# A change to a kernel

A Trainium2 kernel in raw Bass. Each change is traced through the code before it is run; then its result is given, and at the end why.

## The reference

~~~python
import numpy as np
import jax
import jax.numpy as jnp
def _softmax(x, axis=-1):
    return jax.nn.softmax(x, axis=axis)
def _gelu(x):
    return jax.nn.gelu(x, approximate=True)
def _silu(x):
    return jax.nn.silu(x)
def _sigmoid(x):
    return jax.nn.sigmoid(x)
def _layernorm(x, axis=-1, eps=1e-05):
    m = jnp.mean(x, axis=axis, keepdims=True)
    v = jnp.var(x, axis=axis, keepdims=True)
    return (x - m) / jnp.sqrt(v + eps)
def _scatter_add(tgt, idx, src, axis=0):
    return tgt.at[idx].add(src)
def _segment_sum(src, seg, n):
    return jax.ops.segment_sum(src, seg, n)
kernel_name = 'mk_cond_resid_d1_seqx_r2_4806c4'
def setup_inputs(seed: int=0):
    np.random.seed(seed)
    _w = jnp.asarray
    def _rec_inputs():
        import jax
        import jax.numpy as jnp
        _rk = jax.random.key(seed)
        x = 0.000341 + 1 * jax.random.normal(jax.random.fold_in(_rk, 1), (4, 1024, 512), jnp.float32)
        _lenS = 1024 - jax.random.randint(jax.random.fold_in(_rk, 7), (4,), 0, max(1, 1024 // 4) + 1, jnp.int32)
        _lenS2 = 1024 - jax.random.randint(jax.random.fold_in(_rk, 8), (4,), 0, max(1, 1024 // 4) + 1, jnp.int32)
        cond_512 = -0.003599 + 1.01223 * jax.random.normal(jax.random.fold_in(_rk, 11), (4, 256), jnp.float32)
        return (x, cond_512)
    x, cond_512 = _rec_inputs()
    def _L0_cond_setup():
        import jax, jax.numpy as jnp
        import numpy as np
        B, L, D = (8, 1024, 512)
        key = jax.random.key(seed)
        k0, k1, k2, k3 = jax.random.split(key, 4)
        hidden0 = jax.random.normal(k0, (B, D // 2), dtype=jnp.float32)
        hidden1 = jax.random.normal(k1, (B, D // 2), dtype=jnp.float32)
        x = jax.random.normal(k2, (B, L, D), dtype=jnp.float32)
        W = jax.random.normal(k3, (3 * D, D), dtype=jnp.float32) * (1.0 / np.sqrt(3 * D))
        b = jnp.zeros((D,), dtype=jnp.float32)
        return {'hidden0': hidden0, 'hidden1': hidden1, 'x': x, 'W': W, 'b': b}
    _L0_cond_all = _L0_cond_setup()
    _L0_cond_in = {k: v for k, v in _L0_cond_all.items() if k in ('W', 'b')}
    del _L0_cond_all
    return {'x': x, 'cond_512': cond_512, 'L0_cond_W': _L0_cond_in['W'], 'L0_cond_b': _L0_cond_in['b']}
def reference(x, cond_512, L0_cond_W, L0_cond_b):
    import jax
    import jax.numpy as jnp
    def _L0_cond_ref(hidden0, hidden1, x, W, b):
        import jax, jax.numpy as jnp
        import numpy as np
        B, L, D = (8, 1024, 512)
        hidden = jnp.concatenate([hidden0, hidden1], axis=-1)
        x_mean = jnp.mean(x, axis=1, keepdims=True)
        ones_L = jnp.ones((1, L, 1), dtype=x.dtype)
        fused = jnp.concatenate([x, x_mean * ones_L, hidden[:, None, :] * ones_L], axis=-1)
        relation = jax.nn.relu(jnp.einsum('bld,do->blo', fused, W) + b)
        return relation
    x = x + _L0_cond_ref(cond_512, cond_512, x, L0_cond_W, L0_cond_b)
    return x
_drawn_inputs = setup_inputs
def setup_inputs(seed=0):
    import zlib
    import numpy as np
    out = dict(_drawn_inputs(seed))
    spreads = {'L0_cond_b': (0.0, 0.1)}
    factors = {}
    for name, (base, spread) in spreads.items():
        noise = np.random.default_rng([zlib.crc32(name.encode()), seed]).standard_normal(out[name].shape)
        drawn = base * np.exp(spread * noise) if base else spread * noise
        out[name] = jnp.asarray(drawn.astype(out[name].dtype))
    for name, factor in factors.items():
        out[name] = (out[name] * factor).astype(out[name].dtype)
    return out
~~~

## The kernel

This version passes the check below.

~~~python
from contextlib import ExitStack
import concourse.bass as bass
from concourse import mybir
F32 = mybir.dt.float32
F32R = mybir.dt.float32r
BF16 = mybir.dt.bfloat16
ALU = mybir.AluOpType
ACT = mybir.ActivationFunctionType
P = 128
Q = 32
NQ = P // Q
NL = 512
HL = NL // 2
LB = NL // Q
XT_BANKS = 2
Y_BANKS = 4
SLOTS = 4
RELU_RING = 8
BACK_RING = 4
WARM = 14
def build(nc, x, cond, w, bvec, out):
    B, L, D = x.shape
    C = cond.shape[1]
    NK = D // P
    H = L // NL
    G = B * H
    CK = C // P
    LAST = G - 1
    assert D == NK * P and D == NQ * NK * Q and H == 2 and w.shape == (3 * D, D) and 2 * C == D
    assert NK % XT_BANKS == 0 and NK == Y_BANKS == BACK_RING and RELU_RING == H * NK
    pieces = [(0, l, HL, k) for l in (0, HL) for k in range(NK)]
    pieces += [(g, 0, NL, k) for g in range(1, G) for k in range(NK)]
    def pieces_to(g):
        return NK * g + NK * (g > 0 if isinstance(g, int) else 1)
    tiles = [(g, 0, NL, t) for g in range(LAST) for t in range(NK)]
    tiles += [(LAST, l, HL, t) for l in (0, HL) for t in range(NK)]
    def steps_of_x(n, ahead):
        return 1 if SLOTS <= tiles[n][0] + ahead < G else 0
    xv = x.rearrange("b (h lb lm) (j e) -> (b h) j lm lb e", h=H, lm=Q, j=NQ)
    ov = out.rearrange("b (h lb lm) (j e) -> (b h) j lm lb e", h=H, lm=Q, j=NQ)
    wv = w[0:2 * D, :].rearrange("(s j k m) o -> s j m k o", s=2, j=NQ, m=Q)
    w3v = w[2 * D:3 * D, :].rearrange("(r p k) o -> r p k o", r=2, k=CK)
    cv = cond.rearrange("b (p k) -> p b k", k=CK)
    def by_tile(rows):
        return rows.rearrange("p (j t m) -> p t j m", j=NQ, t=NK)
    def as_tiles(rows):
        return rows.rearrange("p t (j m) -> p t j m", j=NQ)
    with ExitStack() as ctx:
        def sb(name, shape, dt=F32):
            return ctx.enter_context(nc.sbuf_tensor(name, shape, dt))
        def psum(name, shape):
            return ctx.enter_context(nc.psum_tensor(name, shape, F32))
        def sem(name):
            return ctx.enter_context(nc.semaphore(name))
        xa = sb("xa", [P, G, LB, P])
        w1 = sb("w1", [P, NK, D])
        w2 = sb("w2", [P, NK, D])
        w3 = sb("w3", [P, 2, CK, D])
        w3sum = sb("w3sum", [P, CK, D])
        w2x = sb("w2x", [P, D])
        ones = sb("ones", [P, P])
        w1h = sb("w1h", [P, NK, NK, P], F32R)
        w1l = sb("w1l", [P, NK, NK, P], F32R)
        xh = sb("xh", [P, SLOTS, NK, NL], F32R)
        xl = sb("xl", [P, SLOTS, NK, NL], F32R)
        relu_t = sb("relu_t", [P, RELU_RING, NL])
        back = sb("back", [P, BACK_RING, LB, Q])
        cond_c = sb("cond_c", [P, B, CK])
        cond_t = sb("cond_t", [P, CK, NQ, Q])
        b_row = sb("b_row", [P, D])
        xsum = sb("xsum", [P, G + 1, NK])
        bsum = sb("bsum", [P, NK])
        const_row = sb("const_row", [P, P])
        bias_row = sb("bias_row", [P, P])
        bias = sb("bias", [P, B, NK, Q])
        warm = sb("warm", [P, NL], BF16)
        act_warm = sb("act_warm", [P, 1])
        ps_xt = psum("ps_xt", [P, XT_BANKS, NL])
        ps_y = psum("ps_y", [P, Y_BANKS, NL])
        ps_const = psum("ps_const", [P, D])
        ps_mean = psum("ps_mean", [P, D])
        x0_landed = [sem(f"x0_landed{h}") for h in range(2)]
        x_landed = [sem(f"x_landed{h}") for h in range(H)]
        w1_landed = [sem(f"w1_landed{k}") for k in range(2)]
        w1_q23_landed = [sem(f"w1_q23_landed{k}") for k in range(2)]
        w2_landed, w3_landed, small_landed = sem("w2_landed"), sem("w3_landed"), sem("small_landed")
        stored = sem("stored")
        warm_zeroed, cond_zeroed, ones_set = sem("warm_zeroed"), sem("cond_zeroed"), sem("ones_set")
        w1h_ready, w1l_ready, w3_added = sem("w1h_ready"), sem("w1l_ready"), sem("w3_added")
        cond_spread, const_summed, const_ready = sem("cond_spread"), sem("const_summed"), sem("const_ready")
        halves_summed, bsum_ready = sem("halves_summed"), sem("bsum_ready")
        w2x_step = sem("w2x_step")
        mean_done, bias_summed, bias_ready = sem("mean_done"), sem("bias_summed"), sem("bias_ready")
        xt_ready, xh_ready, xl_ready = sem("xt_ready"), sem("xh_ready"), sem("xl_ready")
        y_ready, y_saved, relu_done = sem("y_ready"), sem("y_saved"), sem("relu_done")
        turned_back, added = sem("turned_back"), sem("added")
        def load_x0(eng, half):
            lbs = slice(half * LB // 2, (half + 1) * LB // 2)
            for j in range(NQ):
                eng.dma_start(xa[Q * j:Q * j + Q, 0, lbs], xv[0, j, :, lbs]).then_inc(x0_landed[half], 16)
        def load_w1(eng, half, quadrants, landed):
            ks = slice(half * NK // 2, (half + 1) * NK // 2)
            for j in quadrants:
                eng.dma_start(w1[Q * j:Q * j + Q, ks], wv[0, j, :, ks]).then_inc(landed[half], 16)
        block = ctx.enter_context(nc.Block())
        @block.sync
        def _(sp):
            def load_x(g, h):
                for j in range(NQ):
                    sp.dma_start(xa[Q * j:Q * j + Q, g], xv[g, j]).then_inc(x_landed[h], 16)
            load_x0(sp, 0)
            load_w1(sp, 1, range(0, 2), w1_landed)
            load_x0(sp, 1)
            load_x(1, 1)
            sp.dma_start(cond_c[:], cv).then_inc(small_landed, 16)
            sp.dma_start(b_row[:], bvec.partition_broadcast(P)).then_inc(small_landed, 16)
            for j in range(NQ):
                sp.dma_start(w2[Q * j:Q * j + Q], wv[1, j]).then_inc(w2_landed, 16)
            for r in range(2):
                sp.dma_start(w3[:, r], w3v[r]).then_inc(w3_landed, 16)
            load_x(2, 0)
            with sp.Fori(1, B - 1) as b:
                sp.wait_ge(x_landed[1], 16 * NQ * b)
                load_x(H * b + 1, 1)
                sp.wait_ge(x_landed[0], 16 * NQ * b)
                load_x(H * b + 2, 0)
            sp.wait_ge(x_landed[1], 16 * NQ * (B - 1))
            load_x(LAST, 1)
            with sp.Fori(0, LAST) as g:
                sp.wait_ge(added, NK * g + NK)
                for j in range(NQ):
                    sp.dma_start(ov[g, j], xa[Q * j:Q * j + Q, g]).then_inc(stored, 16)
            for half in range(2):
                sp.wait_ge(added, NK * (LAST + half + 1))
                lbs = slice(half * LB // 2, (half + 1) * LB // 2)
                for j in range(NQ):
                    sp.dma_start(ov[LAST, j, :, lbs], xa[Q * j:Q * j + Q, LAST, lbs]).then_inc(stored, 16)
            sp.wait_ge(stored, 16 * NQ * (G + 1))
        @block.gpsimd
        def _(pool):
            load_w1(pool, 0, range(2, NQ), w1_q23_landed)
            load_w1(pool, 1, range(2, NQ), w1_q23_landed)
            nc.gpsimd.memset(cond_t[:], 0.0).then_inc(cond_zeroed, 1)
            for k in range(NK):
                pool.wait_ge(w1_landed[k // 2], 16 * NQ // 2)
                pool.wait_ge(w1_q23_landed[k // 2], 16 * NQ // 2)
                pool.wait_ge(w1h_ready, k + 1)
                nc.gpsimd.tensor_tensor(as_tiles(w1l[:, k]), by_tile(w1[:, k]), as_tiles(w1h[:, k]),
                                        ALU.subtract).then_inc(w1l_ready, 1)
            def residual(g, t, n, lbs=slice(0, LB)):
                pool.wait_ge(turned_back, n)
                rows = xa[:, g, lbs, Q * t:Q * t + Q]
                nc.gpsimd.tensor_tensor(rows, rows, back[:, t, 0:lbs.stop - lbs.start], ALU.add).then_inc(added, 1)
            pool.wait_ge(small_landed, 16 * 2)
            pool.wait_ge(cond_zeroed, 1)
            for j in range(NQ):
                nc.gpsimd.tensor_copy(cond_t[:, :, j, 0:B], cond_c[:].rearrange("p b k -> p k b")).then_inc(cond_spread, 1)
            pool.wait_ge(w3_landed, 16 * 2)
            nc.gpsimd.tensor_tensor(w3sum[:], w3[:, 0], w3[:, 1], ALU.add).then_inc(w3_added, 1)
            with pool.Fori(0, LAST) as g:
                for t in range(NK):
                    residual(g, t, NK * g + t + 1)
            for n, (g, l, nl, t) in enumerate(tiles):
                if g == LAST:
                    residual(g, t, n + 1, slice(l // Q, (l + nl) // Q))
        @block.scalar
        def _(act):
            load_w1(act, 0, range(0, 2), w1_landed)
            act.wait_ge(ones_set, 1)
            nc.scalar.activation(act_warm[:], ones[:, 0:1], ACT.Relu)
            def w1_high(k):
                act.wait_ge(w1_landed[k // 2], 16 * NQ // 2)
                act.wait_ge(w1_q23_landed[k // 2], 16 * NQ // 2)
                nc.scalar.activation(as_tiles(w1h[:, k]), by_tile(w1[:, k]), ACT.Copy).then_inc(w1h_ready, 1)
            def x_high(n):
                g, l, nl, k = pieces[n]
                part = g + 1 if g else l // HL
                act.wait_ge(xt_ready, n + 1)
                nc.scalar.activation(xh[:, g % SLOTS, k, l:l + nl], ps_xt[:, n % XT_BANKS, 0:nl], ACT.Copy,
                                     accum_out=xsum[:, part, k:k + 1]).then_inc(xh_ready, 1)
            def save(n):
                act.wait_ge(y_ready, n + 1)
                nc.scalar.activation(relu_t[:, n % RELU_RING], ps_y[:, n], ACT.Copy).then_inc(y_saved, 1)
            def relu(n):
                g, l, nl, t = tiles[n]
                products, slot = ps_y[:, t, l:l + nl], n % RELU_RING
                if g == 0:
                    act.wait_ge(y_saved, n + 1)
                    products = relu_t[:, slot]
                else:
                    act.wait_ge(y_ready, n + 1)
                    if n >= RELU_RING:
                        act.wait_ge(turned_back, n + 1 - RELU_RING)
                if n % (H * NK) == 0 and l == 0:
                    act.wait_ge(bias_ready, g // H + 1)
                nc.scalar.activation(relu_t[:, slot, 0:nl], products, ACT.Relu,
                                     bias=bias[:, g // H, t, g // H:g // H + 1]).then_inc(relu_done, 1)
            for k in range(NK):
                x_high(k)
                w1_high(k)
            n_x = pieces_to(H) + 1
            for n in range(NK, n_x):
                if n == pieces_to(H) - 1:
                    save(0)
                if n == n_x - 1:
                    for t in range(1, NK):
                        save(t)
                x_high(n)
            for n in range(len(tiles)):
                early = n < pieces_to(SLOTS) - pieces_to(H)
                if early and n != 1:
                    x_high(n_x)
                    n_x += 1
                relu(n)
                for _n in range(steps_of_x(n, 2)):
                    x_high(n_x)
                    n_x += 1
        @block.vector
        def _(dve):
            def turn_x(n):
                g, l, nl, k = pieces[n]
                if k == 0:
                    if g == 0:
                        dve.wait_ge(x0_landed[l // HL], 16 * NQ)
                    else:
                        dve.wait_ge(x_landed[g % H], 16 * NQ * ((g + 1) // H))
                if n >= XT_BANKS:
                    dve.wait_ge(xl_ready, n + 1 - XT_BANKS)
                nc.vector.transpose(ps_xt[:, n % XT_BANKS, 0:nl],
                                    xa[:, g, l // Q:(l + nl) // Q, Q * k:Q * k + Q]).then_inc(xt_ready, 1)
            def x_low(n):
                g, l, nl, k = pieces[n]
                dve.wait_ge(xh_ready, n + 1)
                nc.vector.tensor_tensor(xl[:, g % SLOTS, k, l:l + nl], ps_xt[:, n % XT_BANKS, 0:nl],
                                        xh[:, g % SLOTS, k, l:l + nl], ALU.subtract).then_inc(xl_ready, 1)
            def turn_back(n):
                g, l, nl, t = tiles[n]
                dve.wait_ge(relu_done, n + 1)
                if n >= BACK_RING:
                    dve.wait_ge(added, n + 1 - BACK_RING)
                nc.vector.transpose(back[:, t, 0:nl // Q], relu_t[:, n % RELU_RING, 0:nl].rearrange("p (lb om) -> p lb om", om=Q)
                                    ).then_inc(turned_back, 1)
            def mean_terms(b):
                if b == 0:
                    nc.vector.tensor_tensor(xsum[:, 1], xsum[:, 0], xsum[:, 1], ALU.add).then_inc(halves_summed, 1)
                    dve.wait_ge(w2_landed, 16 * NQ)
                    dve.wait_ge(halves_summed, 1)
                else:
                    dve.wait_ge(mean_done, b)
                    dve.wait_ge(w2x_step, NK * b)
                nc.vector.tensor_tensor(bsum[:], xsum[:, H * b + 1], xsum[:, H * b + 2], ALU.add).then_inc(bsum_ready, 1)
                dve.wait_ge(bsum_ready, b + 1)
                nc.vector.tensor_scalar(w2x[:], w2[:, 0], bsum[:, 0:1], None, ALU.mult).then_inc(w2x_step, 1)
                for k in range(1, NK):
                    dve.wait_ge(w2x_step, NK * b + k)
                    nc.vector.scalar_tensor_tensor(out=w2x[:], in0=w2[:, k], scalar=bsum[:, k:k + 1], in1=w2x[:],
                                                   op0=ALU.mult, op1=ALU.add).then_inc(w2x_step, 1)
            def sum_bias(b):
                dve.wait_ge(mean_done, b + 1)
                for j in range(NQ):
                    rows, cols = slice(Q * j, Q * j + Q), slice(P * j, P * j + P)
                    nc.vector.scalar_tensor_tensor(out=bias_row[rows], in0=ps_mean[rows, cols], scalar=1.0 / L, in1=const_row[rows],
                                                   op0=ALU.mult, op1=ALU.add).then_inc(bias_summed, 1)
                dve.wait_ge(bias_summed, NQ * (b + 1))
                nc.vector.transpose(bias[:, b], bias_row[:].rearrange("p (t b) -> p t b", b=Q)).then_inc(bias_ready, 1)
            def turn_and_split(first, end):
                for n in range(first, end):
                    early = n + 1 < end and pieces[n + 1][3] > 0
                    if early:
                        turn_x(n + 1)
                    x_low(n)
                    if n + 1 < end and not early:
                        turn_x(n + 1)
            nc.vector.memset(warm[:], 0.0).then_inc(warm_zeroed, 1)
            nc.vector.memset(ones[:], 1.0).then_inc(ones_set, 1)
            turn_x(0)
            turn_and_split(0, pieces_to(H))
            mean_terms(0)
            n_x = pieces_to(H)
            turn_x(n_x)
            turn_and_split(n_x, n_x + 1)
            dve.wait_ge(const_summed, 1)
            dve.wait_ge(small_landed, 16 * 2)
            for j in range(NQ):
                rows, cols = slice(Q * j, Q * j + Q), slice(P * j, P * j + P)
                nc.vector.tensor_tensor(const_row[rows], ps_const[rows, cols], b_row[rows, cols], ALU.add).then_inc(const_ready, 1)
            dve.wait_ge(const_ready, NQ)
            sum_bias(0)
            turn_x(n_x + 1)
            turn_and_split(n_x + 1, pieces_to(SLOTS))
            mean_terms(1)
            n_x = pieces_to(SLOTS)
            for n, (g, l, nl, t) in enumerate(tiles):
                if t == 0 and g % H == H - 1 and g < LAST:
                    sum_bias(g // H + 1)
                turn_back(n)
                for _n in range(steps_of_x(n, 3)):
                    if t == 0:
                        turn_x(n_x)
                    if t < NK - 1:
                        turn_x(n_x + 1)
                    x_low(n_x)
                    n_x += 1
                if g + SLOTS - 1 < G and g > 0 and g % H == 0 and t == NK - 1:
                    mean_terms(g // H + 1)
        @block.tensor
        def _(pe):
            pe.wait_ge(warm_zeroed, 1)
            for _n in range(WARM):
                nc.tensor.matmul(ps_mean[:], warm[:, 0:P], warm[:], start=True, stop=True)
            def mm(t, ls, lhs, rhs, start=False, stop=False):
                return nc.tensor.matmul(ps_y[:, t, ls], lhs, rhs, start=start, stop=stop, skip_group_check=True)
            def product(slot, k, t, ls=slice(0, NL)):
                mm(t, ls, w1h[:, k, t], xh[:, slot, k, ls], start=(k == 0))
                mm(t, ls, w1h[:, k, t], xl[:, slot, k, ls])
                return mm(t, ls, w1l[:, k, t], xh[:, slot, k, ls], stop=(k == NK - 1))
            def tile(g, slot, t):
                for k in range(NK):
                    if t == 0:
                        pe.wait_ge(xl_ready, pieces_to(g) + k + 1)
                    last = product(slot, k, t)
                last.then_inc(y_ready, 1)
            def mean_bias(b):
                pe.wait_ge(w2x_step, NK * b + NK)
                nc.tensor.matmul(ps_mean[:], ones[:], w2x[:], start=True, stop=True).then_inc(mean_done, 1)
            for half in range(2):
                ls = slice(half * HL, (half + 1) * HL)
                for k in range(NK):
                    pe.wait_ge(xl_ready, NK * half + k + 1)
                    if half == 0:
                        pe.wait_ge(w1h_ready, k + 1)
                    for t in range(NK):
                        mm(t, ls, w1h[:, k, t], xh[:, 0, k, ls], start=(half == 0 and k == 0))
                        mm(t, ls, w1h[:, k, t], xl[:, 0, k, ls])
            for t in range(NK):
                for k in range(NK):
                    if t == 0:
                        pe.wait_ge(w1l_ready, k + 1)
                    last = mm(t, slice(0, NL), w1l[:, k, t], xh[:, 0, k], stop=(k == NK - 1))
                last.then_inc(y_ready, 1)
            for t in range(NK):
                pe.wait_ge(y_saved, t + 1)
                tile(1, 1, t)
                if t == 0:
                    pe.wait_ge(cond_spread, NQ)
                    pe.wait_ge(w3_added, 1)
                    for k in range(CK):
                        last = nc.tensor.matmul(ps_const[:], cond_t[:, k].rearrange("p j b -> p (j b)"), w3sum[:, k],
                                                start=(k == 0), stop=(k == CK - 1))
                    last.then_inc(const_summed, 1)
                    mean_bias(0)
            def even_group(b):
                for t in range(NK):
                    pe.wait_ge(relu_done, NK * (H * b - 1) + t + 1)
                    tile(H * b, (H * b) % SLOTS, t)
                    if t == 2:
                        pe.wait_ge(bias_ready, b)
                        mean_bias(b)
            with pe.Fori(1, B - 1) as b:
                even_group(b)
                for t in range(NK):
                    pe.wait_ge(relu_done, NK * H * b + t + 1)
                    tile(H * b + 1, (H * b + 1) % SLOTS, t)
            even_group(B - 1)
            for n, (g, l, nl, t) in enumerate(tiles):
                if g == LAST:
                    pe.wait_ge(relu_done, n + 1 - Y_BANKS)
                    for k in range(NK):
                        if n == NK * LAST:
                            pe.wait_ge(xl_ready, pieces_to(g) + k + 1)
                        last = product(g % SLOTS, k, t, slice(l, l + nl))
                    last.then_inc(y_ready, 1)
_INS = ['x', 'cond_512', 'L0_cond_W', 'L0_cond_b']
_OUTS = [((4, 1024, 512), 'float32')]
def kernel(**inputs):
    import numpy as _np
    import concourse.bacc as _bacc
    from concourse import mybir as _mybir
    from concourse.bass_utils import run_bass_kernel_spmd as _run
    nc = _bacc.Bacc("TRN2", target_bir_lowering=False, num_devices=1)
    arrays, args = {}, []
    for name in _INS:
        a = _np.ascontiguousarray(inputs[name])
        arrays[f"in_{name}_dram"] = a
        args.append(nc.dram_tensor(f"in_{name}_dram", a.shape, _mybir.dt.from_np(a.dtype), kind="ExternalInput").ap())
    for i, (shape, dtype) in enumerate(_OUTS):
        dt = _mybir.dt.from_np(_np.dtype(dtype))
        args.append(nc.dram_tensor(f"out_{i}_dram", shape, dt, kind="ExternalOutput").ap())
    build(nc, *args)
    r = _run(nc, [arrays], core_ids=[0])
    return r.results[0]["out_0_dram"]
~~~

## The check

Each version is built for the chip and then run in the instruction-level simulator with its race detector on. The run must end, and the outputs must be finite and agree with the reference within bounds. A version can fail by a data race, a semaphore race, a deadlock, NaN or inf, wrong values, a read of memory that it has not written, or a refusal by the build. The simulator fills memory that was never written with NaN and refuses most reads of bytes that still belong to an earlier tile.

## Change 1, to the kernel above

~~~diff
--- before.py
+++ after.py
@@ -93,7 +93,7 @@
         mean_done, bias_summed, bias_ready = sem("mean_done"), sem("bias_summed"), sem("bias_ready")
         xt_ready, xh_ready, xl_ready = sem("xt_ready"), sem("xh_ready"), sem("xl_ready")
         y_ready, y_saved, relu_done = sem("y_ready"), sem("y_saved"), sem("relu_done")
-        turned_back, added = sem("turned_back"), sem("added")
+        turned_back, added, last_added = sem("turned_back"), sem("added"), sem("last_added")
         def load_x0(eng, half):
             lbs = slice(half * LB // 2, (half + 1) * LB // 2)
             for j in range(NQ):
@@ -102,6 +102,12 @@
             ks = slice(half * NK // 2, (half + 1) * NK // 2)
             for j in quadrants:
                 eng.dma_start(w1[Q * j:Q * j + Q, ks], wv[0, j, :, ks]).then_inc(landed[half], 16)
+        def store_last(eng, quadrants):
+            for half in range(2):
+                eng.wait_ge(last_added, NK * (half + 1))
+                lbs = slice(half * LB // 2, (half + 1) * LB // 2)
+                for j in quadrants:
+                    eng.dma_start(ov[LAST, j, :, lbs], xa[Q * j:Q * j + Q, LAST, lbs]).then_inc(stored, 16)
         block = ctx.enter_context(nc.Block())
         @block.sync
         def _(sp):
@@ -130,12 +136,8 @@
                 sp.wait_ge(added, NK * g + NK)
                 for j in range(NQ):
                     sp.dma_start(ov[g, j], xa[Q * j:Q * j + Q, g]).then_inc(stored, 16)
-            for half in range(2):
-                sp.wait_ge(added, NK * (LAST + half + 1))
-                lbs = slice(half * LB // 2, (half + 1) * LB // 2)
-                for j in range(NQ):
-                    sp.dma_start(ov[LAST, j, :, lbs], xa[Q * j:Q * j + Q, LAST, lbs]).then_inc(stored, 16)
-            sp.wait_ge(stored, 16 * NQ * (G + 1))
+            store_last(sp, range(0, 2))
+            sp.wait_ge(stored, 16 * (NQ * LAST + 2 * NQ))
         @block.gpsimd
         def _(pool):
             load_w1(pool, 0, range(2, NQ), w1_q23_landed)
@@ -147,10 +149,10 @@
                 pool.wait_ge(w1h_ready, k + 1)
                 nc.gpsimd.tensor_tensor(as_tiles(w1l[:, k]), by_tile(w1[:, k]), as_tiles(w1h[:, k]),
                                         ALU.subtract).then_inc(w1l_ready, 1)
-            def residual(g, t, n, lbs=slice(0, LB)):
+            def residual(g, t, n):
                 pool.wait_ge(turned_back, n)
-                rows = xa[:, g, lbs, Q * t:Q * t + Q]
-                nc.gpsimd.tensor_tensor(rows, rows, back[:, t, 0:lbs.stop - lbs.start], ALU.add).then_inc(added, 1)
+                rows = xa[:, g, :, Q * t:Q * t + Q]
+                nc.gpsimd.tensor_tensor(rows, rows, back[:, t], ALU.add).then_inc(added, 1)
             pool.wait_ge(small_landed, 16 * 2)
             pool.wait_ge(cond_zeroed, 1)
             for j in range(NQ):
@@ -160,9 +162,6 @@
             with pool.Fori(0, LAST) as g:
                 for t in range(NK):
                     residual(g, t, NK * g + t + 1)
-            for n, (g, l, nl, t) in enumerate(tiles):
-                if g == LAST:
-                    residual(g, t, n + 1, slice(l // Q, (l + nl) // Q))
         @block.scalar
         def _(act):
             load_w1(act, 0, range(0, 2), w1_landed)
@@ -195,9 +194,13 @@
                     act.wait_ge(bias_ready, g // H + 1)
                 nc.scalar.activation(relu_t[:, slot, 0:nl], products, ACT.Relu,
                                      bias=bias[:, g // H, t, g // H:g // H + 1]).then_inc(relu_done, 1)
-            for k in range(NK):
+            w1_high(0)
+            w1_high(1)
+            x_high(0)
+            x_high(1)
+            for k in range(2, NK):
+                w1_high(k)
                 x_high(k)
-                w1_high(k)
             n_x = pieces_to(H) + 1
             for n in range(NK, n_x):
                 if n == pieces_to(H) - 1:
@@ -207,14 +210,15 @@
                         save(t)
                 x_high(n)
             for n in range(len(tiles)):
-                early = n < pieces_to(SLOTS) - pieces_to(H)
-                if early and n != 1:
+                early = (1, 0, 1, 0, 0, 1, 2, 2)[n] if n < H * NK else 0
+                for _n in range(early):
                     x_high(n_x)
                     n_x += 1
                 relu(n)
                 for _n in range(steps_of_x(n, 2)):
                     x_high(n_x)
                     n_x += 1
+            store_last(act, range(2, NQ))
         @block.vector
         def _(dve):
             def turn_x(n):
@@ -237,7 +241,10 @@
                 g, l, nl, t = tiles[n]
                 dve.wait_ge(relu_done, n + 1)
                 if n >= BACK_RING:
-                    dve.wait_ge(added, n + 1 - BACK_RING)
+                    if n < NK * LAST + BACK_RING:
+                        dve.wait_ge(added, n + 1 - BACK_RING)
+                    else:
+                        dve.wait_ge(last_added, n + 1 - BACK_RING - NK * LAST)
                 nc.vector.transpose(back[:, t, 0:nl // Q], relu_t[:, n % RELU_RING, 0:nl].rearrange("p (lb om) -> p lb om", om=Q)
                                     ).then_inc(turned_back, 1)
             def mean_terms(b):
@@ -255,6 +262,11 @@
                     dve.wait_ge(w2x_step, NK * b + k)
                     nc.vector.scalar_tensor_tensor(out=w2x[:], in0=w2[:, k], scalar=bsum[:, k:k + 1], in1=w2x[:],
                                                    op0=ALU.mult, op1=ALU.add).then_inc(w2x_step, 1)
+            def residual(n):
+                g, l, nl, t = tiles[n]
+                dve.wait_ge(turned_back, n + 1)
+                rows = xa[:, g, l // Q:(l + nl) // Q, Q * t:Q * t + Q]
+                nc.vector.tensor_tensor(rows, rows, back[:, t, 0:nl // Q], ALU.add).then_inc(last_added, 1)
             def sum_bias(b):
                 dve.wait_ge(mean_done, b + 1)
                 for j in range(NQ):
@@ -291,9 +303,14 @@
             mean_terms(1)
             n_x = pieces_to(SLOTS)
             for n, (g, l, nl, t) in enumerate(tiles):
-                if t == 0 and g % H == H - 1 and g < LAST:
-                    sum_bias(g // H + 1)
+                if t == 0 and l == 0:
+                    if g % H == H - 1 and g // H + 1 < B - 1:
+                        sum_bias(g // H + 1)
+                    elif g == H * (B - 1):
+                        sum_bias(B - 1)
                 turn_back(n)
+                if g == LAST:
+                    residual(n)
                 for _n in range(steps_of_x(n, 3)):
                     if t == 0:
                         turn_x(n_x)
@@ -326,11 +343,13 @@
             for half in range(2):
                 ls = slice(half * HL, (half + 1) * HL)
                 for k in range(NK):
-                    pe.wait_ge(xl_ready, NK * half + k + 1)
+                    pe.wait_ge(xh_ready, NK * half + k + 1)
                     if half == 0:
                         pe.wait_ge(w1h_ready, k + 1)
                     for t in range(NK):
                         mm(t, ls, w1h[:, k, t], xh[:, 0, k, ls], start=(half == 0 and k == 0))
+                    pe.wait_ge(xl_ready, NK * half + k + 1)
+                    for t in range(NK):
                         mm(t, ls, w1h[:, k, t], xl[:, 0, k, ls])
             for t in range(NK):
                 for k in range(NK):
~~~

### Trace

1. The diff in order.
   - `last_added`: a new semaphore.
   - `store_last(eng, quadrants)`: stores `xa[..., LAST, lbs]` after `last_added` 4 and 8, incrementing `stored`.
   - sync: its last-group loop becomes `store_last(sp, range(0, 2))`; the final wait is rewritten.
   - gpsimd: `residual` loses `lbs`, and the tail for group 7 goes.
   - scalar: reorders `w1_high`/`x_high`, replaces the `early` rule by a tuple, and ends with `store_last(act, range(2, NQ))`.
   - vector: `turn_back` splits its wait; `residual(n)` is added; `sum_bias(3)` moves from group 5 to group 6.
   - tensor: in group 0, xh products wait on `xh_ready`, and xl products follow in a second loop.

2. Constants: B=4, H=2, NK=4, G=8, LAST=7. Pieces: 8 for group 0, then 4 each, so 36; `pieces_to(2)`=12, `pieces_to(4)`=20. Tiles: n=0..27 for groups 0 to 6, n=28..31 for the first half of group 7, n=32..35 for the second.

3. Do the stores count right? Groups 0 to 6 give 7*4=28 DMAs. `store_last` gives 2 halves * 2 quadrants on each of two engines, 8 in all. The total is 36*16=576, and the wait is 16*(28+8)=576. SP and ACT both increment `stored`, unordered with each other. Can a partial set meet the wait? No: 576 needs every increment, and nothing waits on a smaller value. The Trainium skill's DMA page says only the full increment means the data landed, which is what this total requires.

4. Is the stored data complete? `last_added` 4 follows `residual(28..31)`, which are the four t of lbs 0:8. Value 8 adds lbs 8:16. The second half's writes to `xa` touch other lb rows than the DMA in flight reads. Both engines wait themselves, so neither leans on the other's order. Closed.

5. The new DVE residual: `rows = xa[:, g, l // Q:(l + nl) // Q, Q * t:Q * t + Q]` has shape [128, 8, 32], and `back[:, t, 0:nl // Q]` has the same. All operands are fp32 in SBUF from partition 0, so the two inputs start in one quadrant. It reads `back` after `dve.wait_ge(turned_back, n + 1)`, incremented by the `turn_back(n)` just issued; the wait matters, since the Trainium skill's Vector page says queue order does not make a same-engine read-after-write safe, and it is there. Earlier reads of `xa` for group 7 are the transposes in `turn_x(32..35)`; `x_low` waited on `xh_ready`, which ACT raises after `xt_ready`, so those reads are complete. The loads were waited through `x_landed`.

6. Reuse of `back` slots. n=28 waits `added` 25, n=31 waits `added` 28. Pool's Fori gives 7*4=28, so 28 is reached. n=32 is not below 28+4, and waits `last_added` 32+1-4-28=1, from `residual(28)`, which read slot 0. n=35 waits 4, from `residual(31)`. No wait names an `added` above 28 any more: sync's own largest is 4*6+4=28. Pool's remaining `residual` passes full rows and `back[:, t]`, 16 by 32 each, as before.

7. ACT start: `w1_high(0), w1_high(1), x_high(0), x_high(1), w1_high(2), x_high(2), w1_high(3), x_high(3)`. Could this stall? The first two need only the w1 DMAs of half 0, issued by ACT and Pool with no prior wait. DVE meanwhile does `turn_x(0)`, `turn_x(1)`, then waits for `xh_ready` 1, which comes. Pool's w1l waits `w1h_ready` in k order, matching the increments. No cycle.

8. PE group 0. At half 0, k=0 it waits `xh_ready` 1 and `w1h_ready` 1, issues four xh products with start, waits `xl_ready` 1, and issues four xl products. Piece index 4*half+k matches `xh[:, 0, k, ls]`. Each bank's start matmul is still its first. Half 1 has no start: the Trainium skill's PSUM page says the first matmul clears bits over the whole 2 KiB bank, so columns 256..511 are overwritten at half 1, k=0. With xh first and xl after on the same columns, the sum stays whole. PE and DVE reading xh together only read.

9. The `early` tuple sums 1+0+1+0+0+1+2+2=7, from `n_x`=13 up to 20; the old rule also gave seven (n=0..7 but 1). Then `steps_of_x(n, 2)` covers groups 2 to 5, 16 pieces, ending at 36. Is there a cycle? DVE finishes x_low(13..19) and `mean_terms(1)` before `turn_back(0)`, so ACT must pass x_high(19) with no turned-back result. x_high(18) and x_high(19) precede relu(7); relu(0..6) carry no `turned_back` wait, since n < 8. relu(4..7) need `y_ready` 5..8, from PE's tile(1,1,t), which waits only on `y_saved`, xl 9..12, the constants and, in `mean_bias(0)`, `w2x_step` 4, from `mean_terms(0)`. PE's next tile, group 2 t=0, needs `relu_done` 5 and xl 13..16; x_high(15) comes before relu(5), and relu(5) needs only tile(1,1,1), issued earlier. So everything advances. Slots 2 and 3 receive their first writes here.

10. `sum_bias`. g=1 gives sum_bias(1), g=3 gives sum_bias(2); g=5 has 5//2+1=3, not below 3; g=6 at t=0 gives sum_bias(3); g=7 gives 4, excluded. So `bias_ready` reaches 4 once. Who waits? relu(24) waits 4. DVE is then past turn_back(23), which needs relu(23) and `added` 20. sum_bias(3) needs `mean_done` 4, from PE at group 6, t=2: it waits `relu_done` 23, `bias_ready` 3 (done at g=3) and `w2x_step` 16, from `mean_terms(3)` after n=19. None of these needs relu(24). PE's t=3 needs `relu_done` 24, i.e. relu(23). No cycle. n=32 satisfies n % 8 == 0, but `l == 0` fails in relu, so no fifth wait.

11. Writes into `bias_row` by sum_bias(3) follow its previous transpose: `mean_done` 4 comes after PE waited `bias_ready` 3. `ps_mean` is rewritten only after that same wait. PE meanwhile writes `ps_y` and DVE reads `ps_mean`, distinct banks.

12. At the end, ACT's store waits block nothing: relu(35) is already issued, and DVE's turn_back(35) and residual(35) need only that and `last_added` 4.

13. Every place closes. The riskiest new access is the DVE residual writing `xa` while two queues store its halves; `eng.wait_ge(last_added, NK * (half + 1))` with disjoint lb ranges closes it, and the `turned_back` wait closes its read. A lesser doubt is `stored` shared by two issuing engines, met only at its full total. The forecast is a pass.

Verdict before the run: it passes the check (chance of passing: 90 in 100).

### Result

The version passed the check.

## Why change 1 passed

A near version deadlocked:

~~~text
DeadlockException: Deadlock detected!
simulate(): machine quiescent with 11 timeline(s) still parked — deadlock:
  Core 0: DVE waits for ACT, ACT waits for DVE.
  The program has branches, so an instruction said to be still to come may never run.
  Core 0: DVE is stuck at I-645 (TensorTensor, kernel.py:238): xh_ready (Sem128) is 18 and must be >= 19. ACT I-415 (Activation, kernel.py:178) would add 1, but comes 2 instructions after I-412, where ACT is stuck; 15 more instructions would add to it.
[cut]
~~~

From that version to this one:

~~~diff
--- before.py
+++ after.py
@@ -211,5 +211,5 @@
                 x_high(n)
             for n in range(len(tiles)):
-                early = 0 if n >= H * NK else 1 if n in (0, 2) or n > NK else 2 if n == H * NK - 1 else 0
+                early = (1, 0, 1, 0, 0, 1, 2, 2)[n] if n < H * NK else 0
                 for _n in range(early):
                     x_high(n_x)
~~~

The easiest place to break was the count of `x_high` calls before `relu(8)`. DVE runs `turn_and_split(n_x + 1, pieces_to(SLOTS))` and `mean_terms(1)` before its first `turn_back`, so it needs `xh_ready` 20 before `turned_back` can become 1. On ACT, `relu(8)` is the first to hold `act.wait_ge(turned_back, n + 1 - RELU_RING)`, there asking for 1. ACT must therefore have issued pieces 13 to 19, seven of them, by then. `early = (1, 0, 1, 0, 0, 1, 2, 2)[n] if n < H * NK else 0` sums to 7, so `n_x` goes from 13 to 20.

The near version's expression tests `n > NK` before `n == H * NK - 1`, so its 2 is never reached. It yields 1, 0, 1, 0, 0, 1, 1, 1, a sum of 5, and `n_x` stops at 18. That agrees with the message: `xh_ready` is 18 and DVE's subtract needs 19. The next `x_high` comes behind `relu(8)`, where ACT is likely held on `turned_back`. The message's one plus 15 further increments are the 16 that `steps_of_x(n, 2)` still gives. The rule is in the code: each in-order engine holds the instruction the other awaits.

On a chip. No chip run of this version is shown, and a pass in the simulator leaves that open.

The trace in hindsight. The forecast was right. Step 9 decided it: it summed the tuple to 7, placed `x_high(18)` and `x_high(19)` before `relu(7)`, and noted that DVE needs all of pieces 13 to 19 before `turn_back(0)`. The run settles the doubts of steps 6, 7 and 10 about cycles, and in the simulator those of steps 3 to 5 about the shared `stored` total and the vector-engine residual. Step 13 ranks the residual as riskiest, while the near version's failure lay in the schedule of step 9. No step rested on left-out lines.

To carry over. When a change redistributes one engine's look-ahead work between other instructions, sum the counts, conditional branches in evaluation order included, and compare with what the partner engine consumes before it gives the first increment that engine waits for.
